# A change to a kernel

A Trainium2 kernel in raw Bass. Each change is traced through the code before it is run; then its result is given, and at the end why.

## The inputs

From the reference program:

~~~python
kernel_name = 'mk_gnn_resnorm_d4_gnn_r16_9bc49c'
~~~

The reference program's inputs, by name, type and shape:

~~~text
x: float32 [3125, 128]
src: int32 [50000]
dst: int32 [50000]
edge_attr_128: float32 [50000, 128]
edge_weight: float32 [50000]
L0_gnn_W1: float32 [128, 128]
L0_gnn_b1: float32 [128]
L0_gnn_W2: float32 [128, 128]
L0_gnn_b2: float32 [128]
L0_gnn_W3: float32 [128, 128]
L0_gnn_b3: float32 [128]
L1_gnn_weight_l: float32 [128, 128]
L1_gnn_weight_r: float32 [128, 128]
L1_gnn_att: float32 [1, 4, 32]
L1_gnn_bias: float32 [128]
L2_gnn_W_f: float32 [384, 128]
L2_gnn_b_f: float32 [128]
L2_gnn_W_s: float32 [384, 128]
L2_gnn_b_s: float32 [128]
L3_gnn_conv_W: float32 [10, 128, 128]
L3_gnn_conv_b: float32 [10, 128]
L3_gnn_ln_g: float32 [10, 128]
L3_gnn_ln_b: float32 [10, 128]
L3_gnn_res_W: float32 [128, 128]
L3_gnn_res_b: float32 [128]
L3_gnn_res_g: float32 [128]
L3_gnn_res_beta: float32 [128]
~~~

## The kernel

This version passes the check below. Parts that the changes do not touch are left out, as marked.

~~~python
import numpy as np
import concourse.bass as bass
from concourse import mybir
F32 = mybir.dt.float32
I32 = mybir.dt.int32
BF16 = mybir.dt.bfloat16
ALU = mybir.AluOpType
ACT = mybir.ActivationFunctionType
AX = mybir.AxisListType
N = 3125
E = 50000
D = 128
T = 125
NS = N // T
G = 6
NG = -(-N // G)
EB = 512
PARTS = 3
# ... lines 19 to 35 left out
    def take(self, name):
        self.taken.append(self.nc.alloc_semaphore(name))
        return self.taken[-1]
# ... lines 39 to 42 left out
    def end(self):
        self.nc.clear_and_free_semaphores(self.taken)
        self.nc.all_engine_barrier()
        self.taken = []
        self.begin(self.c)
def dram_scratch(nc):
    return {
        "edges": nc.dram_tensor("edge_list", [E + 128, 4], F32).ap(),
# ... lines 51 to 53 left out
        "pair_dst": nc.dram_tensor("pair_dst_rows", [KP, 128], BF16).ap(),
        "breaks": nc.dram_tensor("segment_break_rows", [4, KP, 128], BF16).ap(),
        "p_src": nc.dram_tensor("gate_source_rows", [N, 2 * D], F32).ap(),
    }
def constants(nc, c):
    s_c = c["sems"].take("constants_step")
# ... lines 60 to 70 left out
            o.link(nc.gpsimd.tensor_copy(c["ramp"][:, :], ramp_i))
# ... lines 72 to 91 left out
def edge_lanes(nc, c, d, x_src, x_dst, x_w, x, columns):
    from contextlib import ExitStack
    with ExitStack() as ctx:
        def sb(name, shape, dt=F32):
            return ctx.enter_context(nc.sbuf_tensor(name, shape, dt))
        def pb(name, shape, dt=F32):
            return ctx.enter_context(nc.psum_tensor(name, shape, dt))
# ... lines 99 to 118 left out
        first = sb("row_first", [ER, 1])
# ... lines 120 to 137 left out
        left = sb("edges_left", [128, GC])
# ... lines 139 to 145 left out
        p_t = pb("lanes_psum", [128, GC, 4, 128])
# ... lines 147 to 150 left out
         s_lt, s_tab, s_p, s_lx, s_xt, s_xc) = (c["sems"].take("lanes_" + n) for n in names)
        s_row = [c["sems"].take(f"search_row_gathered_{k}") for k in range(GC)]
        s_gl = [c["sems"].take(f"lanes_gathered_{k}") for k in range(GC)]
        s_fix = c["sems"].take("lanes_made_local")
        block = ctx.enter_context(nc.Block())
        @block.sync
        def _(sp):
            sp.dma_start(ei[:, 1, :], x_dst.rearrange("(p c) -> p c", p=ER)).then_inc(s_ld, 16)
            sp.dma_start(ei[:, 0, :], x_src.rearrange("(p c) -> p c", p=ER)).then_inc(s_ls, 16)
            sp.wait_ge(s_pad, 1)
            sp.dma_start(d["edges"][E:E + 128, :], pad[:, :]).then_inc(s_st, 16)
            sp.wait_ge(s_el, 1)
            sp.wait_ge(s_wp, 1)
            sp.dma_start(d["edges"][0:E, :].rearrange("(p c) w -> p (c w)", p=ER), el[:, :, :].rearrange("p c w -> p (c w)")).then_inc(s_st, 16)
        @block.scalar
        def _(act):
            act.dma_start(wi[:, :], x_w.rearrange("(p c) -> p c", p=ER)).then_inc(s_lw, 16)
            act.wait_ge(s_ld, 16)
            act.wait_ge(s_ls, 16)
            act.dma_start(xn.rearrange("p c f -> p (c f)"), x.rearrange("(p c) f -> p (c f)", p=T)).then_inc(s_lx, 16)
            for q in range(NXQ):
                n = min(4, NS - 4 * q)
                act.wait_ge(s_xt, q + 1)
                nc.scalar.copy(c["x_t"][:, :].rearrange("f (p c) -> f c p", c=NS)[:, 4 * q:4 * q + n, :], p_t[:, q % GC, 0:n, 0:T]).then_inc(s_xc, 1)
            for k in range(GC):
                act.wait_ge(s_lt, k + 1)
                nc.scalar.copy(c["lane_words"][:, :, k * 128:(k + 1) * 128], p_t[:, k, 0:3, :]).then_inc(s_tab, 1)
# ... lines 178 to 221 left out
                m = nc.tensor.matmul(p_n[:, k:k + 1], below[:, k * 128:(k + 1) * 128], c["ones"][0:ER, 0:1], start=True, stop=True)
# ... lines 223 to 227 left out
                t = nc.tensor.transpose(p_t[:, s // 4 % GC, s % 4, 0:T], xn[:, s, :], c["ident"][0:T, 0:T])
# ... lines 229 to 237 left out
                m = nc.tensor.matmul(p_s[:, 1, k:GC], c["ones"][:, :], extra[:, 0:GC - k], start=False, stop=k == GC - 1)
# ... lines 239 to 248 left out
                    m = nc.tensor.transpose(p_t[:, k, w, :], lanes[:, k, :, w], c["ident"][:, :])
# ... lines 250 to 306 left out
                i = vec.tensor_scalar(begun[:, k, :], c["ramp"][:, 0:UO], base[:, k:k + 1], None, ALU.is_ge)
# ... lines 308 to 313 left out
def build_adjacency(nc, c, d, stage, ly):
    from contextlib import ExitStack
    with ExitStack() as ctx:
        def sb(name, shape, dt=F32):
            return ctx.enter_context(nc.sbuf_tensor(name, shape, dt))
        CELLS, RING, BANKS, EXTRA_AT = NS * G, 6, 6, 2
# ... lines 320 to 335 left out
        acc = ctx.enter_context(nc.psum_tensor("adjacency_sum", [128, BANKS, 512], F32))
# ... lines 337 to 344 left out
         s_af, s_ao, s_d, s_v, s_in, s_rt, s_n, s_t, s_c) = (c["sems"].take("build_" + n) for n in names)
        s_st = c["adj_stored"]
# ... lines 347 to 350 left out
        block = ctx.enter_context(nc.Block())
# ... lines 352 to 372 left out
                    g.tensor_scalar(xohr[:, 0:T], c["ramp"][:, 0:T], more[:, 0:1], None, ALU.is_equal)
                    wait_alone(pool, c, s_loc, i + 1)
                    g.tensor_scalar(xcell[:, :], c["ramp"][:, 0:CELLS], local[:, 0:1], more[:, 2:3], ALU.is_equal, ALU.mult).then_inc(s_oo, 1)
# ... lines 376 to 396 left out
                    vec.tensor_tensor(ohr[:, k, 0:m, 0:T], c["ramp"][:, 0:T].unsqueeze(1).to_broadcast([128, m, T]),
                                      tab[:, 0, g0:g0 + m].unsqueeze(2).to_broadcast([128, m, T]), ALU.is_equal)
                for q, g in enumerate(u):
                    i = vec.tensor_scalar(cell[:, k, q, :], c["ramp"][:, 0:CELLS], tab[:, 1, g:g + 1], tab[:, 2, g:g + 1], ALU.is_equal, ALU.mult)
# ... lines 401 to 405 left out
                    vec.tensor_scalar(steps[:, :], c["ramp"][0:1, 0:UO], float(EL), float(EL), ALU.mult, ALU.add).then_inc(s_xv, 1)
# ... lines 407 to 471 left out
            def onehots(n):
                b, j, u = units[n]
                k, m = n % RING, len(u)
                at = byact.index(n)
                if at >= 1:
                    act.wait_ge(s_ao, at)
                for q, g in enumerate(u):
                    i = nc.scalar.activation(far[:, q, :], c["ramp"][:, 0:T], ACT.Abs, bias=tab[:, 0, g:g + 1], scale=-1.0)
                i.then_inc(s_af, 1)
                act.wait_ge(s_af, at + 1)
                nc.scalar.activation(ohr[:, k, 0:m, 0:T], far[:, 0:m, :], ACT.Relu, bias=1.0, scale=-1.0).then_inc(s_ao, 1)
# ... lines 483 to 526 left out
    def sb(name, shape, dt=F32):
        return nc.alloc_sbuf_tensor(name, shape, dt)
    return {
        "sems": Semaphores(nc),
        "ramp": sb("ramp", [128, 640]),
        "lane_i": sb("lane_i", [128, 1], I32), "lane": sb("lane", [128, 1]),
        "ones": sb("ones", [128, 128]), "ident": sb("ident", [128, 128]), "mean_w": sb("mean_w", [128, 128]), "center_w": sb("center_w", [128, 128]),
        "pair_src": sb("pair_src", [128, KP], I32), "pair_dst": sb("pair_dst_local", [128, KP]),
# ... lines 535 to 537 left out
        "x_t": sb("x_t", [128, N]), "h_t": sb("h_t", [128, N]),
    }
CW = 500
# ... lines 541 to 544 left out
HEADS, HF = 4, 32
SLOPE = 0.2
LOG_EXP = "natural_log_exp_and_others"
def scope(nc, stack):
    def sb(name, shape, dt=F32):
        return stack.enter_context(nc.sbuf_tensor(name, shape, dt))
    def pb(name, shape, dt=F32):
        return stack.enter_context(nc.psum_tensor(name, shape, dt))
    return sb, pb
# ... lines 554 to 557 left out
PQ = 4
KP = NU + NS - 1
KP += -KP % 32
NPB = KP // PQ
LAYERS_AT = 20
# ... lines 563 to 566 left out
        sb, pb = scope(nc, ctx)
# ... lines 568 to 575 left out
        self.after = sb("pairs_up_to_tile", [NS - 1, 1])
# ... lines 577 to 592 left out
            c["sems"].take("path_" + n) for n in names)
# ... lines 594 to 640 left out
                m = nc.tensor.matmul(ps[0:NS - 1, 0, 0:1], self.below[:, t, :], c["ones"][:, 0:1], start=t == 0, stop=t == UTL - 1)
# ... lines 642 to 644 left out
            nc.tensor.matmul(ps[:, 1, 0:KP], c["ones"][0:NS - 1, :], self.passed[:, :], start=True, stop=True).then_inc(self.s_gr, 1)
# ... lines 646 to 657 left out
                m = nc.tensor.transpose(ps[0:KC, 1, a * 128:(a + 1) * 128], c["pair_dst"][:, a * KC:(a + 1) * KC], c["ident"][:, :])
# ... lines 659 to 661 left out
                nc.tensor.matmul(ps[:, k, 0:KP], self.step[:, w, :], c["pair_dst"][:, :], start=True, stop=False)
                o, i = ((1, KP), (0, KP - 1)) if w == 0 else ((0, KP - 1), (1, KP))
                m = nc.tensor.matmul(ps[:, k, o[0]:o[1]], self.edge[:, w, :], c["pair_dst"][:, i[0]:i[1]], start=False, stop=True)
# ... lines 665 to 670 left out
                    m = nc.tensor.transpose(turned[:, w, a, :], self.differs[:, w, a * KC:(a + 1) * KC], c["ident"][:, :])
# ... lines 672 to 677 left out
                    m = nc.tensor.matmul(turned[0:1, w, a, 0:KC], self.breaks[:, 2 + w, a, e:e + 1], c["ident"][0:KC, 0:KC], start=True, stop=True)
            m.then_inc(self.s_pt, 1)
    def vector(self, dve, n):
        c, ps, vec, breaks = self.c, self.ps, self.nc.vector, self.breaks
# ... lines 682 to 693 left out
            vec.tensor_scalar(self.passed[:, :], c["ramp"][0:NS - 1, 0:KP], self.after[:, 0:1], None, ALU.is_ge).then_inc(self.s_ps, 1)
        if n == 4:
            dve.wait_ge(self.s_gr, 1)
            self.o.link(vec.tensor_tensor(self.unit[:, :], c["ramp"][:, 0:KP], ps[:, 1, 0:KP], ALU.subtract))
# ... lines 698 to 701 left out
            vec.tensor_copy(c["pair_tile"][:, :], ps[0:1, 1, 0:KP])
            vec.tensor_scalar(c["pair_node"][:, :], ps[0:1, 1, 0:KP], float(T), None, ALU.mult)
            self.o.link(vec.tensor_scalar(c["pair_edge"][:, :], self.unit[0:1, :], 128.0, None, ALU.mult))
        if n == 6:
            dve.wait_ge(self.s_pd, 1)
            vec.tensor_tensor(c["pair_dst"][:, :], ps[:, 2, 0:KP], self.shift[:, :], ALU.subtract).then_inc(self.s_dl, 1)
            dve.wait_ge(self.s_pr, 1)
            vec.tensor_copy(c["pair_src"][:, :], ps[:, 0, 0:KP]).then_inc(self.s_dl, 1)
# ... lines 710 to 714 left out
                vec.tensor_tensor(self.differs[:, w, :], ps[:, k, 0:KP], c["pair_dst"][:, :], ALU.not_equal).then_inc(self.s_bm, 1)
# ... lines 716 to 727 left out
SPANS = [(k, min(BW, N - k)) for k in range(0, N, BW)]
READY = [[s for s in range(NS) if k < (s + 1) * T <= k + n] for k, n in SPANS]
# ... lines 730 to 733 left out
FIRST_PARTS = 5
TABLES_AT = 19
class Layers:
    def __init__(self, nc, c, ctx, tag, weights, vectors, norm, ring=None):
        sb, _ = scope(nc, ctx)
        self.c, self.tag, self.norm, self.weights, self.vectors = c, tag, norm, weights, vectors
        self.held = 0 if ring is None else HELD
        self.L = L = len(weights)
        self.nv = len(vectors)
        self.w = sb(tag + "_weights", [128, L, D])
        self.rows = sb(tag + "_vector_rows", [self.nv * L, D])
# ... lines 745 to 752 left out
    def take(self):
        self.s_a = [self.c["sems"].take(f"{self.tag}_adjacency_loaded_{k}") for k in range(2)]
# ... lines 755 to 762 left out
    def load_layer(self, eng, l):
        eng.dma_start(self.w[:, l, :], self.weights[l]).then_inc(self.s_w, 16)
        for r, v in enumerate(self.vectors):
            eng.dma_start(self.rows[r * self.L + l:r * self.L + l + 1, :], v[l].unsqueeze(0)).then_inc(self.s_w, 16)
# ... lines 767 to 876 left out
    def there(self, j):
        return 0 <= j < NSP
# ... lines 879 to 1039 left out
def gcn_layers(nc, c, d, ly, tail, path=None, branch=None, nodes=None, tables=None, head=None):
# ... lines 1041 to 1043 left out
    with ExitStack() as ctx:
        sb, pb = scope(nc, ctx)
        CM, BIAS = BW, 64
# ... lines 1047 to 1093 left out
        def _(pool):
            if path is not None:
                path.pool(pool)
            if branch is not None:
                branch.pool(pool)
# ... lines 1099 to 1111 left out
            def multiply(l, b):
                m = l * NSP + b
                if l >= 1:
                    pe.wait_ge(s_out, (l - 1) * NSP + b + 1)
                if m >= 2:
                    pe.wait_ge(s_hs, m - 1)
                x = c["x_t"] if l == 0 else c["h_t"]
                for j, s in enumerate(READY[b]):
                    i = nc.tensor.matmul(hp[0:T, m % 2, j, :], x[:, s * T:(s + 1) * T], w[:, l, :], start=True, stop=True)
                i.then_inc(s_hm, 1)
# ... lines 1122 to 1225 left out
        def _(dve):
# ... lines 1227 to 1244 left out
            def scale(l, b):
                m = l * NSP + b
                s0, k = READY[b][0], len(READY[b])
# ... lines 1248 to 1295 left out
def four(nc, eng, table, b, top):
    return nc.values_load_multi_w_load_instructions(table[0:1, b * PQ:(b + 1) * PQ], engines=(eng.engine,), min_val=0, max_val=top)[1]
SB = 16
NSB = KP // SB
# ... lines 1300 to 1302 left out
HOLD = BEHIND + 6
def attention(nc, c, d, att, rows, acc, meanwhile):
    from contextlib import ExitStack
    with ExitStack() as ctx:
        sb, pb = scope(nc, ctx)
        HW = HF + 1
        SW = HEADS * HW
        L = PQ * 128
        NL = HEADS * SB
        att_c = sb("att_column", [128, 1])
        att_bd = c["att_by_head"]
        first = sb("superblock_first_node", [T, NSB])
# ... lines 1315 to 1317 left out
        xj = sb("source_rows", [128, HOLD, PQ, D])
        dr = sb("att_node_rows", [T, 4, L], BF16)
        oht = sb("att_node_onehot_t", [T, 2, L], BF16)
        far = sb("node_distance", [128, PQ, T])
        oh = sb("att_node_onehot", [128, 4, PQ, T])
# ... lines 1323 to 1339 left out
        scale = sb("carried_scale", [T, HEADS])
        msg = sb("messages", [128, 2, PQ, HEADS, HW])
        p_z = pb("score_terms_psum", [128, 2, 512])
# ... lines 1343 to 1345 left out
        p_a = pb("pair_sum_psum", [128, 2, 512])
        p_T, p_r, p_c, p_k = p_x[0:NL, 0:128], p_x[0:1, 128:128 + 2 * NL], p_x[0:NL, 384:386], p_x[0:T, 388:388 + HEADS]
# ... lines 1348 to 1353 left out
        s_g = [c["sems"].take(f"att_sources_gathered_{k}") for k in range(HOLD)]
        s_dr = [c["sems"].take(f"att_node_rows_loaded_{k}") for k in range(4)]
        s_bk = [c["sems"].take(f"att_breaks_loaded_{k}") for k in range(3)]
        block = ctx.enter_context(nc.Block())
# ... lines 1358 to 1364 left out
        def _(pool):
            for b in range(NPB):
                if b >= HOLD:
                    pool.wait_ge(s_msg, b - HOLD + 1)
                for q in range(PQ):
                    pool.indirect_dma_start(xj[:, b % HOLD, q, :], None, d["h_r"],
                                            bass.IndirectOffsetOnAxis(ap=c["pair_src"][:, b * PQ + q:b * PQ + q + 1], axis=0)).then_inc(s_g[b % HOLD], 16)
            for b in range(NPB - HOLD, NPB):
                pool.wait_ge(s_g[b % HOLD], 16 * PQ * (b // HOLD + 1))
# ... lines 1374 to 1396 left out
        def _(pe):
# ... lines 1398 to 1441 left out
            def scatter(b):
                pe.wait_ge(s_msg, b + 1)
                pe.wait_ge(s_oh, b + 1)
                if b >= LATE:
                    pe.wait_ge(s_O, PQ * (b - 1))
                elif b >= 1:
                    pe.wait_ge(s_O, PQ * b)
                for q in range(PQ):
                    m = nc.tensor.matmul(sums(b)[0:T, q // 2, (q % 2) * SW:(q % 2 + 1) * SW], oh[:, b % 4, q, :],
                                         msg[:, b % 2, q, :, :].rearrange("p h f -> p (h f)"), start=True, stop=True)
                m.then_inc(s_A, 1)
# ... lines 1453 to 1471 left out
        def _(act):
# ... lines 1473 to 1480 left out
            def onehots(b):
                if b >= 1:
                    act.wait_ge(s_oh, b)
                for q in range(PQ):
                    k = b * PQ + q
                    i = nc.scalar.activation(far[:, q, :], c["ramp"][:, 0:T], ACT.Abs, bias=c["pair_dst"][:, k:k + 1], scale=-1.0)
                i.then_inc(s_far, 1)
                act.wait_ge(s_far, b + 1)
                if b >= 4:
                    act.wait_ge(s_A, b - 3)
                nc.scalar.activation(oh[:, b % 4, :, :], far[:, :, :], ACT.Relu, bias=1.0, scale=-1.0).then_inc(s_oh, 1)
# ... lines 1492 to 1645 left out
class Bridge:
# ... lines 1647 to 1651 left out
        self.s_w, self.s_n = (c["sems"].take("bridge_" + n) for n in ("weights_loaded", "weights_negated"))
    def load(self, eng, nc, w_f, w_s, b_f, b_s, att_bias):
        for t in range(2):
            eng.dma_start(self.w[:, t, 0:D], w_f[t * D:(t + 1) * D, :]).then_inc(self.s_w, 16)
            eng.dma_start(self.w[:, t, D:2 * D], w_s[t * D:(t + 1) * D, :]).then_inc(self.s_w, 16)
        eng.dma_start(self.bias[:, 0:D], b_f.unsqueeze(0).to_broadcast([T, D])).then_inc(self.s_w, 16)
        eng.dma_start(self.bias[:, D:2 * D], b_s.unsqueeze(0).to_broadcast([T, D])).then_inc(self.s_w, 16)
        with nc.allow_non_contiguous_dma(reason="one value to a partition"):
# ... lines 1660 to 1698 stand in the diff
                s0, n = GROUPS[g]
                pe.wait_ge(s_y, g + 1)
                if g >= 1:
                    pe.wait_ge(s_t, g)
                for k in range(n):
                    m = nc.tensor.transpose(p_t[:, k, 0:T], y[:, g % 2, k, :], c["ident"][0:T, 0:T])
                m.then_inc(s_tt, 1)
            def center(g):
                cols = GROUPS[g][1] * T
                pe.wait_ge(s_t, g + 1)
                if g >= 2:
                    pe.wait_ge(s_o, g - 1)
                nc.tensor.matmul(p_c[:, g % 2, 0:cols], c["center_w"][:, :], t[:, g % 2, 0:cols], start=True, stop=True).then_inc(s_c, 1)
            def variance(g):
# ... lines 1713 to 1740 stand in the diff
            def squares(g):
                cols = GROUPS[g][1] * T
                act.wait_ge(s_c, g + 1)
                if g >= 2:
                    act.wait_ge(s_o, g - 1)
                nc.scalar.activation(sq[:, g % 2, 0:cols], p_c[:, g % 2, 0:cols], ACT.Square).then_inc(s_sq, 1)
# ... lines 1747 to 1779 stand in the diff
            vec.memset(eps[:, :], EPS).then_inc(s_e, 1)
            def normed(g):
                s0, n = GROUPS[g]
                a = acc[:, 0, s0:s0 + n, :].rearrange("r s (h f) -> r s h f", h=HEADS)
                vec.tensor_tensor(acc[:, 0, s0:s0 + n, :], acc[:, 0, s0:s0 + n, :], acc[:, 1, s0:s0 + n, :], ALU.add).then_inc(s_sm, 1)
                dve.wait_ge(s_sm, g + 1)
                vec.tensor_scalar(den[:, g % 2, 0:n, :], a[:, :, :, HF:HW].rearrange("r s h o -> r s (h o)"), 1e-16, None, ALU.max).then_inc(s_sg, 1)
                dve.wait_ge(s_sg, g + 1)
# ... lines 1788 to 1793 left out
            def added(g):
                s0, n = GROUPS[g]
                dve.wait_ge(s_tt, g + 1)
                if g >= 2:
                    dve.wait_ge(s_c, g - 1)
                vec.scalar_tensor_tensor(t[:, g % 2, 0:n * T].rearrange("f (s r) -> f s r", r=T), p_t[:, 0:n, 0:T], br.att_bias[:, 0:1],
                                         c["x_t"][:, s0 * T:(s0 + n) * T].rearrange("f (s r) -> f s r", r=T), ALU.add, ALU.add).then_inc(s_t, 1)
            def scaled(g):
# ... lines 1802 to 1973 stand in the diff
                    dve.wait_ge(s_z, b - 1)
                vec.tensor_scalar(oht[:, b % 2, :], dr[:, b % 4, :], c["lane"][0:T, 0:1], None, ALU.is_equal).then_inc(s_oht, 1)
                if b >= 4:
                    dve.wait_ge(s_A, b - 3)
                vec.tensor_tensor(oh[:, b % 4, :, :], c["ramp"][:, 0:T].unsqueeze(1).to_broadcast([128, PQ, T]),
                                  c["pair_dst"][:, b * PQ:(b + 1) * PQ].unsqueeze(2).to_broadcast([128, PQ, T]), ALU.is_equal).then_inc(s_oh, 1)
            def add(b):
# ... lines 1981 to 1985 left out
            def softplus(b):
# ... lines 1987 to 1990 left out
            def message(b):
                dve.wait_ge(s_gt, b + 1)
                dve.wait_ge(s_oh, b + 1)
                if b >= 2:
                    dve.wait_ge(s_A, b - 1)
                vec.tensor_tensor(msg[:, b % 2, :, :], gt[:, :, :], sp_[:, :, D:W], ALU.mult).then_inc(s_msg, 1)
            def merge(b):
                node = four(nc, dve, c["pair_node"], b, N - T)
# ... lines 1999 to 2005 stand in the diff
                    if DONE[j] == b:
                        dve.wait_ge(s_O, PQ * (b + 1))
# ... lines 2008 to 2015 stand in the diff
                    softplus(b - 1)
                if b + 2 < NPB:
                    onehots(b + 2)
                if b >= 1:
                    message(b - 1)
                if b + 1 < NPB:
                    add(b + 1)
# ... lines 2023 to 2027 left out
def graph_network(nc, a, out):
# ... lines 2029 to 2035 left out
    L = a["L3_gnn_conv_W"].shape[0]
    deep = {n: [a["L3_gnn_" + n][l] for l in range(L)] for n in ("conv_W", "conv_b", "ln_g", "ln_b")}
    layers, middle = ExitStack(), ExitStack()
    lz = Layers(nc, c, layers, "deep", deep["conv_W"] + [a["L3_gnn_res_W"]], [deep["conv_b"] + [a["L3_gnn_res_b"]], deep["ln_g"] + [a["L3_gnn_res_g"]],
                                                                              deep["ln_b"] + [a["L3_gnn_res_beta"]]], True)
    near = middle.enter_context(nc.sbuf_tensor("near_room", [128, PARTS * NS * D // 2], F32))
    rows = near[0:T, :].bitcast(BF16).rearrange("r (p s f) -> r p s f", p=PARTS, s=NS)
    with ExitStack() as held:
# ... lines 2044 to 2046 left out
        ly = Layers(nc, c, held, "gcn", [a[f"L0_gnn_W{i}"] for i in (1, 2, 3)], [[a[f"L0_gnn_b{i}"] for i in (1, 2, 3)]], False, columns)
# ... lines 2048 to 2062 left out
        gcn_layers(nc, c, d, ly, norm, path=path, tables=TablesTail(nc, c, d, held, norm, (a["L1_gnn_weight_l"], a["L1_gnn_weight_r"]), rows, near, path))
    c["sems"].end()
    wf, ws = a["L2_gnn_W_f"], a["L2_gnn_W_s"]
    with middle:
        sb, _ = scope(nc, middle)
        wide = sb("wide_room", [128, 2 * NS * HEADS * (HF + 1)])
        acc = wide[0:T, :].rearrange("r (w s f) -> r w s f", w=2, s=NS)
        br = Bridge(nc, c, middle)
# ... lines 2071 to 2080 stand in the diff
        branch = Residual(nc, c, ctx, L)
        gcn_layers(nc, c, d, lz, None, branch=branch, nodes=NodesNorm(nc, c, ctx, branch.sum, out), head=NormHead(nc, c, "norm2"))
_INS = ['x', 'src', 'dst', 'edge_attr_128', 'edge_weight', 'L0_gnn_W1', 'L0_gnn_b1', 'L0_gnn_W2', 'L0_gnn_b2', 'L0_gnn_W3', 'L0_gnn_b3',
        'L1_gnn_weight_l', 'L1_gnn_weight_r', 'L1_gnn_att', 'L1_gnn_bias', 'L2_gnn_W_f', 'L2_gnn_b_f', 'L2_gnn_W_s', 'L2_gnn_b_s',
        'L3_gnn_conv_W', 'L3_gnn_conv_b', 'L3_gnn_ln_g', 'L3_gnn_ln_b', 'L3_gnn_res_W', 'L3_gnn_res_b', 'L3_gnn_res_g', 'L3_gnn_res_beta']
def kernel(**inputs):
    import numpy as _np
    import concourse.bacc as _bacc
# ... lines 2089 to 2092 left out
    for name in _INS:
        a = _np.ascontiguousarray(inputs[name])
        if name == 'edge_attr_128':
            rows = _np.zeros((E + EB, D), a.dtype)
# ... lines 2097 to 2104 left out
~~~

## The check

Each version is built for the chip and then run in the instruction-level simulator with its race detector on. The run must end, and the outputs must be finite and agree with the reference within bounds. A version can fail by a data race, a semaphore race, a deadlock, NaN or inf, wrong values, a read of memory that it has not written, or a refusal by the build. The simulator fills memory that was never written with NaN and refuses most reads of bytes that still belong to an earlier tile. The race detector takes semaphore waits and drains, with what follows from them, as order. Queue order serves between TensorE's matmuls and transposes, except in the row-tile case below; on another engine it does not order a compute instruction's write after an earlier compute instruction's read, whatever the distance. It also counts as data races, when nothing orders them, two engines on one PSUM bank and 32-partition quadrant, reads included; two matmuls from different row tiles of one tiling mode into one bank and quadrant; and two Pool instructions in which different Q7 cores both read or both write the same 16 partitions, the cores being counted from each operand's start partition. A wait on an engine's compute instruction covers its earlier compute instructions. Most reads of SBUF or PSUM bytes last written under another tensor's name are refused, padding included.

## Change 1, to the kernel above

~~~diff
--- before.py
+++ after.py
@@ -1660,39 +1660,100 @@
             eng.dma_start(self.att_bias[:, :], att_bias.unsqueeze(1)).then_inc(self.s_w, 16)
     LOADS = 16 * 7
 GROUPS = [(s, min(4, NS - s)) for s in range(0, NS, 4)]
-def bridge(nc, c, d, br, acc, rows):
+def bridge_and_gate(nc, c, d, br, acc, rows, ea, w_f, w_s, ly, room):
     from contextlib import ExitStack
     with ExitStack() as ctx:
         sb, pb = scope(nc, ctx)
         HW, W, NG_ = HF + 1, 2 * D, len(GROUPS)
+        near, wide = room
+        out = near[0:T, 0:2 * 4 * W].rearrange("r (k s f) -> r k s f", k=2, s=4)
+        y = near[0:T, 8 * W:8 * W + 8 * D].rearrange("r (k s f) -> r k s f", k=2, s=4)
+        t = near[:, 8 * W + 8 * D:8 * W + 8 * D + 2 * CW].rearrange("f (k c) -> f k c", k=2)
+        we = sb("edge_weights", [128, W])
+        xj = near[:, 0:4 * PQ * W].rearrange("p (k q f) -> p k q f", k=4, q=PQ)
+        e_n = sb("edge_features", [128, 4, PQ, D])
+        e_t = sb("edge_features_t", [128, 2, PQ * 128])
+        dr = sb("gate_node_rows", [T, 4, PQ * 128], BF16)
+        oh = sb("gate_node_onehot", [128, 4, PQ, T])
+        oht = sb("gate_node_onehot_t", [T, 2, PQ * 128], BF16)
+        z = wide[:, N:N + 2 * PQ * W].rearrange("p (k q f) -> p k q f", k=2, q=PQ)
+        lg = sb("gate_core_log", [128, 2, PQ, W])
+        sp_ = sb("gate_core_softplus", [128, PQ, W])
+        gt = sb("gate", [128, PQ, D])
+        msg = sb("gate_messages", [128, 2, PQ, D])
+        odd = wide[:, 0:N]
         den = sb("weight_sum", [T, 2, 4, HEADS])
         inv = sb("weight_sum_inverse", [T, 2, 4, HEADS])
-        y = sb("attention_rows", [T, 2, 4, D])
-        t = sb("norm1_sum", [128, 2, CW])
         sq = sb("norm1_squares", [128, 2, CW])
         eps = sb("norm1_eps", [128, 1])
-        full = sb("gate_target_full", [T, 3, 4, W])
-        out = sb("gate_source_stage", [T, 2, 4, W])
-        p_t = pb("attention_turned", [128, 4, 128])
-        p_c = pb("norm1_centred", [128, 2, 512])
-        p_v = pb("norm1_variance", [128, 512])
-        p_m = pb("gate_tables_psum", [T, 2, 4, W])
+        left = sb("gate_target_rest", [T, 3, 4, W])
+        banks = pb("gate_banks", [128, 8, 512])
+        p_t = banks[:, 0, :].rearrange("f (k r) -> f k r", k=4)
+        p_v = banks[:, 1, :]
+        p_c = banks[:, 2:4, :]
+        p_src = banks[0:T, 4:6, :].rearrange("r a (b f) -> r (a b) f", b=2)
+        p_tgt = [banks[0:T, k:k + 2, :].rearrange("r a (b f) -> r (a b) f", b=2) for k in (6, 4, 2)]
+        p_e = banks[:, 0:2, :]
+        p_z = banks[:, 2:6, :].rearrange("p (k a) c -> p k a c", k=2)
+        p_a = banks[:, 6:8, :]
         names = ("eps_ready", "halves_added", "sums_guarded", "sums_inverse", "tiles_normed", "tiles_turned", "sum_ready", "centred", "squares_ready", "variance_ready",
-                 "log_ready", "deviation_ready", "out", "targets_multiplied", "sources_multiplied", "targets_biased", "sources_copied")
-        (s_e, s_sm, s_sg, s_si, s_y, s_tt, s_t, s_c, s_sq, s_vr, s_ln, s_dv, s_o, s_mt, s_ms, s_f, s_sc) = (c["sems"].take("bridge_" + n) for n in names)
-        s_p = [c["sems"].take(f"bridge_part_{k}_ready") for k in range(PARTS)]
-        s_r = [c["sems"].take(f"bridge_rest_{k}_ready") for k in range(PARTS - 1)]
+                 "log_ready", "deviation_ready", "out", "targets_multiplied", "sources_multiplied", "sources_copied", "first_part", "rest", "second_part", "third_part")
+        (s_e, s_sm, s_sg, s_si, s_y, s_tt, s_t, s_c, s_sq, s_vr, s_l1, s_dv, s_o, s_mt, s_ms, s_sc, s_p0, s_r, s_p1, s_p2) = (
+            c["sems"].take("bridge_" + n) for n in names)
         s_st = [c["sems"].take(f"bridge_sources_stored_{k}") for k in range(2)]
+        names = ("weights_loaded", "weights_negated", "sums_cleared", "onehot", "onehot_t", "edge_t", "edge_t_copied",
+                 "core_sum", "core_sum_read", "core_abs", "core_exp", "log", "softplus", "gate", "messages", "pair_sums", "node_sums", "columns_summed")
+        (s_w, s_wn, s_cl, s_oh, s_oht, s_eT, s_et, s_z, s_zr, s_ab, s_ex, s_ln, s_sp, s_gt, s_msg, s_A, s_O, s_fin) = (
+            c["sems"].take("gate_" + n) for n in names)
+        s_g = [c["sems"].take(f"gate_sources_gathered_{k}") for k in range(4)]
+        s_ed = [c["sems"].take(f"gate_edges_loaded_{k}") for k in range(4)]
+        s_dr = [c["sems"].take(f"gate_node_rows_loaded_{k}") for k in range(4)]
         block = ctx.enter_context(nc.Block())
         def there(g):
             return 0 <= g < NG_
+        @block.gpsimd
+        def _(pool):
+            nc.gpsimd.memset(c["h_t"][:, :], 0.0).then_inc(s_cl, 1)
+            pool.wait_ge(s_y, NG_)
+            nc.gpsimd.memset(odd[:, :], 0.0).then_inc(s_cl, 1)
+            for k in range(2):
+                pool.wait_ge(s_st[k], 16 * len(range(k, NG_, 2)))
+            for b in range(NPB):
+                if b >= 4:
+                    pool.wait_ge(s_zr, b - 3)
+                for q in range(PQ):
+                    pool.indirect_dma_start(xj[:, b % 4, q, :], None, d["p_src"],
+                                            bass.IndirectOffsetOnAxis(ap=c["pair_src"][:, b * PQ + q:b * PQ + q + 1], axis=0)).then_inc(s_g[b % 4], 16)
+            for b in range(NPB - 4, NPB):
+                pool.wait_ge(s_g[b % 4], 16 * PQ * (b // 4 + 1))
         @block.sync
         def _(sp):
+            def edges(b):
+                k = b % 4
+                if b >= 4:
+                    sp.wait_ge(s_oht, b - 3)
+                sp.dma_start(dr[:, k, :], d["pair_dst"][b * PQ:(b + 1) * PQ, :].rearrange("k e -> (k e)").unsqueeze(0).to_broadcast([T, PQ * 128])
+                             ).then_inc(s_dr[k], 16)
+                first = four(nc, sp, c["pair_edge"], b, E + EB - 128)
+                if b >= 4:
+                    sp.wait_ge(s_eT, b - 3)
+                for q in range(PQ):
+                    sp.dma_start(e_n[:, k, q, :], ea[bass.ds(first[q], 128), :]).then_inc(s_ed[k], 16)
+            sp.dma_start(we[:, 0:D], w_f[2 * D:3 * D, :]).then_inc(s_w, 16)
+            sp.dma_start(we[:, D:W], w_s[2 * D:3 * D, :]).then_inc(s_w, 16)
+            for b in range(4):
+                edges(b)
             for g, (s0, n) in enumerate(GROUPS):
                 sp.wait_ge(s_sc, g + 1)
                 sp.dma_start(d["p_src"][s0 * T:(s0 + n) * T, :].rearrange("(s r) f -> r s f", r=T), out[:, g % 2, 0:n, :]).then_inc(s_st[g % 2], 16)
-            for k in range(2):
-                sp.wait_ge(s_st[k], 16 * len(range(k, NG_, 2)))
+            for b in range(4, NPB):
+                edges(b)
+                if 0 <= b - LAYERS_AT < ly.L:
+                    ly.load_layer(sp, b - LAYERS_AT)
+            sp.wait_ge(ly.s_w, ly.loads)
+            for b in range(NPB - 4, NPB):
+                sp.wait_ge(s_ed[b % 4], 16 * PQ * (b // 4 + 1))
+                sp.wait_ge(s_dr[b % 4], 16 * (b // 4 + 1))
         @block.tensor
         def _(pe):
             def turn(g):
@@ -1713,28 +1774,84 @@
                 cols = GROUPS[g][1] * T
                 pe.wait_ge(s_sq, g + 1)
                 if g >= 1:
-                    pe.wait_ge(s_ln, g)
+                    pe.wait_ge(s_l1, g)
                 nc.tensor.matmul(p_v[:, 0:cols], c["mean_w"][:, :], sq[:, g % 2, 0:cols], start=True, stop=True).then_inc(s_vr, 1)
-            def multiply(g):
+            def sources(g):
                 s0, n = GROUPS[g]
                 pe.wait_ge(s_o, g + 1)
-                for w, (done, read) in enumerate(((s_ms, s_sc), (s_mt, s_f))):
-                    if g >= 1:
-                        pe.wait_ge(read, g)
-                    for k in range(n):
-                        m = nc.tensor.matmul(p_m[:, 1 - w, k, :], c["x_t"][:, (s0 + k) * T:(s0 + k + 1) * T], br.w[:, 1 - w, :], start=True, stop=True)
-                    m.then_inc(done, 1)
+                if g >= 1:
+                    pe.wait_ge(s_sc, g)
+                for k in range(n):
+                    m = nc.tensor.matmul(p_src[:, k, :], c["x_t"][:, (s0 + k) * T:(s0 + k + 1) * T], br.w[:, 1, :], start=True, stop=True)
+                m.then_inc(s_ms, 1)
+            def targets(g):
+                s0, n = GROUPS[g]
+                pe.wait_ge(s_o, g + 1)
+                if g == 1:
+                    pe.wait_ge(s_sc, NG_)
+                if g == 2:
+                    pe.wait_ge(s_o, NG_)
+                if g >= 3:
+                    pe.wait_ge(s_r, g - 2)
+                for k in range(n):
+                    nc.tensor.matmul(p_tgt[g % 3][:, k, :], c["ones"][0:1, 0:T], br.bias[0:1, :], start=True, stop=False)
+                    m = nc.tensor.matmul(p_tgt[g % 3][:, k, :], c["x_t"][:, (s0 + k) * T:(s0 + k + 1) * T], br.w[:, 0, :], start=False, stop=True)
+                m.then_inc(s_mt, 1)
+            def transposes(b):
+                pe.wait_ge(s_ed[b % 4], 16 * PQ * (b // 4 + 1))
+                if b >= 2:
+                    pe.wait_ge(s_et, b - 1)
+                for q in range(PQ):
+                    m = nc.tensor.transpose(p_e[:, b % 2, q * 128:(q + 1) * 128], e_n[:, b % 4, q, :], c["ident"][:, :])
+                m.then_inc(s_eT, 1)
+            def core(b):
+                tile = four(nc, pe, c["pair_tile"], b, NS - 1)
+                pe.wait_ge(s_et, b + 1)
+                pe.wait_ge(s_oht, b + 1)
+                if b >= 2:
+                    pe.wait_ge(s_zr, b - 1)
+                for q in range(PQ):
+                    o = p_z[:, b % 2, q // 2, (q % 2) * W:(q % 2 + 1) * W]
+                    nc.tensor.matmul(o, e_t[:, b % 2, q * 128:(q + 1) * 128], we[:, :], start=True, stop=False)
+                    for p in range(PARTS):
+                        m = nc.tensor.matmul(o, oht[:, b % 2, q * 128:(q + 1) * 128], rows[:, p, bass.ds(tile[q], 1), :].rearrange("r o f -> r (o f)"),
+                                             start=False, stop=p == PARTS - 1)
+                m.then_inc(s_z, 1)
+            def scatter(b):
+                pe.wait_ge(s_msg, b + 1)
+                if b >= 2:
+                    pe.wait_ge(s_O, PQ * (b - 1))
+                for q in range(PQ):
+                    m = nc.tensor.matmul(p_a[:, b % 2, q * T:(q + 1) * T], msg[:, b % 2, q, :], oh[:, b % 4, q, :], start=True, stop=True)
+                m.then_inc(s_A, 1)
             pe.wait_ge(br.s_n, 2)
             turn(0)
             for i in range(NG_ + 2):
                 if there(i):
                     center(i)
                 if there(i - 2):
-                    multiply(i - 2)
+                    sources(i - 2)
                 if there(i + 1):
                     turn(i + 1)
                 if there(i):
                     variance(i)
+                if i == NG_:
+                    targets(0)
+            pe.wait_ge(s_wn, 1)
+            transposes(0)
+            transposes(1)
+            for g in range(1, NG_):
+                targets(g)
+            pe.wait_ge(s_p2, NG_)
+            core(0)
+            for b in range(NPB):
+                if b + 1 < NPB:
+                    core(b + 1)
+                if b + 2 < NPB:
+                    transposes(b + 2)
+                if b >= 1:
+                    scatter(b - 1)
+            scatter(NPB - 1)
         @block.scalar
         def _(act):
             nc.scalar.preload_act_table_set(LOG_EXP)
@@ -1747,33 +1864,62 @@
             def deviation(g):
                 cols = GROUPS[g][1] * T
                 act.wait_ge(s_vr, g + 1)
-                nc.scalar.activation(sq[:, g % 2, 0:cols], p_v[:, 0:cols], ACT.Ln, bias=eps[:, 0:1]).then_inc(s_ln, 1)
-                act.wait_ge(s_ln, g + 1)
+                nc.scalar.activation(sq[:, g % 2, 0:cols], p_v[:, 0:cols], ACT.Ln, bias=eps[:, 0:1]).then_inc(s_l1, 1)
+                act.wait_ge(s_l1, g + 1)
                 nc.scalar.activation(sq[:, g % 2, 0:cols], sq[:, g % 2, 0:cols], ACT.Exp, scale=-0.5).then_inc(s_dv, 1)
-            def sources(g):
+            def copy_sources(g):
                 n = GROUPS[g][1]
                 act.wait_ge(s_ms, g + 1)
                 if g >= 2:
                     act.wait_ge(s_st[g % 2], g // 2 * 16)
-                nc.scalar.copy(out[:, g % 2, 0:n, :], p_m[:, 1, 0:n, :]).then_inc(s_sc, 1)
-            def part(p, g):
+                nc.scalar.copy(out[:, g % 2, 0:n, :], p_src[:, 0:n, :]).then_inc(s_sc, 1)
+            def first_part(g):
                 s0, n = GROUPS[g]
-                act.wait_ge(s_f if p == 0 else s_r[p - 1], g + 1)
-                nc.scalar.copy(rows[:, p, s0:s0 + n, :], full[:, g % 3, 0:n, :]).then_inc(s_p[p], 1)
+                act.wait_ge(s_mt, g + 1)
+                nc.scalar.copy(rows[:, 0, s0:s0 + n, :], p_tgt[g % 3][:, 0:n, :]).then_inc(s_p0, 1)
+            def second_part(g):
+                s0, n = GROUPS[g]
+                act.wait_ge(s_r, g + 1)
+                nc.scalar.copy(rows[:, 1, s0:s0 + n, :], left[:, g % 3, 0:n, :]).then_inc(s_p1, 1)
+            def copy_edges(b):
+                act.wait_ge(s_eT, b + 1)
+                if b >= 2:
+                    act.wait_ge(s_z, b - 1)
+                nc.scalar.copy(e_t[:, b % 2, :], p_e[:, b % 2, :]).then_inc(s_et, 1)
+            def gate(b):
+                act.wait_ge(s_sp, b + 1)
+                if b >= 1:
+                    act.wait_ge(s_msg, b)
+                nc.scalar.activation(gt[:, :, :], sp_[:, :, 0:D], ACT.Exp, scale=-1.0).then_inc(s_gt, 1)
             act.wait_ge(s_e, 1)
-            for i in range(NG_ + 5):
-                if there(i - 3):
-                    part(0, i - 3)
+            for i in range(NG_ + 2):
                 if there(i):
                     squares(i)
-                if there(i - 4):
-                    part(1, i - 4)
-                if there(i - 5):
-                    part(2, i - 5)
                 if there(i - 2):
-                    sources(i - 2)
+                    copy_sources(i - 2)
                 if there(i):
                     deviation(i)
+            first_part(0)
+            copy_edges(0)
+            copy_edges(1)
+            for g in range(1, NG_ + 1):
+                if there(g):
+                    first_part(g)
+                second_part(g - 1)
+            for b in range(NPB):
+                act.wait_ge(s_zr, b + 1)
+                if b >= 2:
+                    act.wait_ge(s_sp, b - 1)
+                nc.scalar.activation(lg[:, b % 2, :, :], z[:, b % 2, :, :], ACT.Abs).then_inc(s_ab, 1)
+                if b >= 1:
+                    gate(b - 1)
+                act.wait_ge(s_ab, b + 1)
+                nc.scalar.activation(lg[:, b % 2, :, :], lg[:, b % 2, :, :], ACT.Exp, scale=-1.0).then_inc(s_ex, 1)
+                act.wait_ge(s_ex, b + 1)
+                nc.scalar.activation(lg[:, b % 2, :, :], lg[:, b % 2, :, :], ACT.Ln, bias=1.0).then_inc(s_ln, 1)
+                if b + 2 < NPB:
+                    copy_edges(b + 2)
+            gate(NPB - 1)
         @block.vector
         def _(dve):
             vec = nc.vector
@@ -1802,172 +1948,16 @@
                 s0, n = GROUPS[g]
                 dve.wait_ge(s_dv, g + 1)
                 vec.tensor_tensor(c["x_t"][:, s0 * T:(s0 + n) * T], p_c[:, g % 2, 0:n * T], sq[:, g % 2, 0:n * T], ALU.mult).then_inc(s_o, 1)
-            def biased(g):
-                n = GROUPS[g][1]
-                dve.wait_ge(s_mt, g + 1)
+            def rest(g):
+                s0, n = GROUPS[g]
+                dve.wait_ge(s_p0, g + 1)
                 if g >= 3:
-                    dve.wait_ge(s_p[2], g - 2)
-                vec.tensor_tensor(full[:, g % 3, 0:n, :], p_m[:, 0, 0:n, :], br.bias[:, :].unsqueeze(1).to_broadcast([T, n, W]), ALU.add).then_inc(s_f, 1)
-            def rest(p, g):
+                    dve.wait_ge(s_p2, g - 2)
+                vec.tensor_tensor(left[:, g % 3, 0:n, :], p_tgt[g % 3][:, 0:n, :], rows[:, 0, s0:s0 + n, :], ALU.subtract).then_inc(s_r, 1)
+            def third_part(g):
                 s0, n = GROUPS[g]
-                dve.wait_ge(s_p[p], g + 1)
-                vec.tensor_tensor(full[:, g % 3, 0:n, :], full[:, g % 3, 0:n, :], rows[:, p, s0:s0 + n, :], ALU.subtract).then_inc(s_r[p], 1)
-            normed(0)
-            dve.wait_ge(br.s_w, br.LOADS)
-            vec.tensor_scalar(br.w[:, :, 0:D], br.w[:, :, 0:D], -1.0, None, ALU.mult).then_inc(br.s_n, 1)
-            vec.tensor_scalar(br.bias[:, 0:D], br.bias[:, 0:D], -1.0, None, ALU.mult).then_inc(br.s_n, 1)
-            normed(1)
-            for i in range(NG_ + 5):
-                if there(i):
-                    added(i)
-                if there(i - 1):
-                    scaled(i - 1)
-                if there(i - 3):
-                    rest(0, i - 3)
-                if there(i + 2):
-                    normed(i + 2)
-                if there(i - 4):
-                    rest(1, i - 4)
-                if there(i - 2):
-                    biased(i - 2)
-def gated_conv(nc, c, d, ea, w_f, w_s, rows, ly, room):
-    from contextlib import ExitStack
-    with ExitStack() as ctx:
-        sb, pb = scope(nc, ctx)
-        W = 2 * D
-        we = sb("edge_weights", [128, W])
-        near, wide = room
-        xj = near[:, 0:4 * PQ * W].rearrange("p (k q f) -> p k q f", k=4, q=PQ)
-        e_n = sb("edge_features", [128, 4, PQ, D])
-        e_t = sb("edge_features_t", [128, 2, PQ * 128])
-        dr = sb("gate_node_rows", [T, 4, PQ * 128], BF16)
-        oh = sb("gate_node_onehot", [128, 4, PQ, T])
-        oht = sb("gate_node_onehot_t", [T, 2, PQ * 128], BF16)
-        z = wide[:, N:N + 2 * PQ * W].rearrange("p (k q f) -> p k q f", k=2, q=PQ)
-        lg = sb("gate_core_log", [128, 2, PQ, W])
-        sp_ = sb("gate_core_softplus", [128, PQ, W])
-        gt = sb("gate", [128, PQ, D])
-        msg = sb("gate_messages", [128, 2, PQ, D])
-        odd = wide[:, 0:N]
-        p_e = pb("edge_t_psum", [128, 2, PQ * 128])
-        p_z = pb("gate_core_psum", [128, 2, 2, 512])
-        p_a = pb("gate_sum_psum", [128, 2, 512])
-        names = ("weights_loaded", "weights_negated", "sums_cleared", "onehot", "onehot_t", "edge_t", "edge_t_copied",
-                 "core_sum", "core_sum_read", "core_abs", "core_exp", "log", "softplus", "gate", "messages", "pair_sums", "node_sums", "columns_summed")
-        (s_w, s_wn, s_cl, s_oh, s_oht, s_eT, s_et, s_z, s_zr, s_ab, s_ex, s_ln, s_sp, s_gt, s_msg, s_A, s_O, s_fin) = (
-            c["sems"].take("gate_" + n) for n in names)
-        s_g = [c["sems"].take(f"gate_sources_gathered_{k}") for k in range(4)]
-        s_e = [c["sems"].take(f"gate_edges_loaded_{k}") for k in range(4)]
-        s_dr = [c["sems"].take(f"gate_node_rows_loaded_{k}") for k in range(4)]
-        block = ctx.enter_context(nc.Block())
-        @block.gpsimd
-        def _(pool):
-            for b in range(NPB):
-                if b >= 4:
-                    pool.wait_ge(s_zr, b - 3)
-                for q in range(PQ):
-                    pool.indirect_dma_start(xj[:, b % 4, q, :], None, d["p_src"],
-                                            bass.IndirectOffsetOnAxis(ap=c["pair_src"][:, b * PQ + q:b * PQ + q + 1], axis=0)).then_inc(s_g[b % 4], 16)
-            for b in range(NPB - 4, NPB):
-                pool.wait_ge(s_g[b % 4], 16 * PQ * (b // 4 + 1))
-        @block.sync
-        def _(sp):
-            sp.dma_start(we[:, 0:D], w_f[2 * D:3 * D, :]).then_inc(s_w, 16)
-            sp.dma_start(we[:, D:W], w_s[2 * D:3 * D, :]).then_inc(s_w, 16)
-            for b in range(NPB):
-                k = b % 4
-                if b >= 4:
-                    sp.wait_ge(s_oht, b - 3)
-                sp.dma_start(dr[:, k, :], d["pair_dst"][b * PQ:(b + 1) * PQ, :].rearrange("k e -> (k e)").unsqueeze(0).to_broadcast([T, PQ * 128])
-                             ).then_inc(s_dr[k], 16)
-                first = four(nc, sp, c["pair_edge"], b, E + EB - 128)
-                if b >= 4:
-                    sp.wait_ge(s_eT, b - 3)
-                for q in range(PQ):
-                    sp.dma_start(e_n[:, k, q, :], ea[bass.ds(first[q], 128), :]).then_inc(s_e[k], 16)
-                if 0 <= b - LAYERS_AT < ly.L:
-                    ly.load_layer(sp, b - LAYERS_AT)
-            sp.wait_ge(ly.s_w, ly.loads)
-            for b in range(NPB - 4, NPB):
-                sp.wait_ge(s_e[b % 4], 16 * PQ * (b // 4 + 1))
-                sp.wait_ge(s_dr[b % 4], 16 * (b // 4 + 1))
-        @block.tensor
-        def _(pe):
-            def transposes(b):
-                pe.wait_ge(s_e[b % 4], 16 * PQ * (b // 4 + 1))
-                if b >= 2:
-                    pe.wait_ge(s_et, b - 1)
-                for q in range(PQ):
-                    m = nc.tensor.transpose(p_e[:, b % 2, q * 128:(q + 1) * 128], e_n[:, b % 4, q, :], c["ident"][:, :])
-                m.then_inc(s_eT, 1)
-            def core(b):
-                tile = four(nc, pe, c["pair_tile"], b, NS - 1)
-                pe.wait_ge(s_et, b + 1)
-                pe.wait_ge(s_oht, b + 1)
-                if b >= 2:
-                    pe.wait_ge(s_zr, b - 1)
-                for q in range(PQ):
-                    o = p_z[:, b % 2, q // 2, (q % 2) * W:(q % 2 + 1) * W]
-                    nc.tensor.matmul(o, e_t[:, b % 2, q * 128:(q + 1) * 128], we[:, :], start=True, stop=False)
-                    for p in range(PARTS):
-                        m = nc.tensor.matmul(o, oht[:, b % 2, q * 128:(q + 1) * 128], rows[:, p, bass.ds(tile[q], 1), :].rearrange("r o f -> r (o f)"),
-                                             start=False, stop=p == PARTS - 1)
-                m.then_inc(s_z, 1)
-            def scatter(b):
-                pe.wait_ge(s_msg, b + 1)
-                if b >= 2:
-                    pe.wait_ge(s_O, PQ * (b - 1))
-                for q in range(PQ):
-                    m = nc.tensor.matmul(p_a[:, b % 2, q * T:(q + 1) * T], msg[:, b % 2, q, :], oh[:, b % 4, q, :], start=True, stop=True)
-                m.then_inc(s_A, 1)
-            pe.wait_ge(s_wn, 1)
-            transposes(0)
-            transposes(1)
-            core(0)
-            for b in range(NPB):
-                if b + 1 < NPB:
-                    core(b + 1)
-                if b + 2 < NPB:
-                    transposes(b + 2)
-                if b >= 1:
-                    scatter(b - 1)
-            scatter(NPB - 1)
-        @block.scalar
-        def _(act):
-            nc.scalar.preload_act_table_set(LOG_EXP)
-            def copy_edges(b):
-                act.wait_ge(s_eT, b + 1)
-                if b >= 2:
-                    act.wait_ge(s_z, b - 1)
-                nc.scalar.copy(e_t[:, b % 2, :], p_e[:, b % 2, :]).then_inc(s_et, 1)
-            def gate(b):
-                act.wait_ge(s_sp, b + 1)
-                if b >= 1:
-                    act.wait_ge(s_msg, b)
-                nc.scalar.activation(gt[:, :, :], sp_[:, :, 0:D], ACT.Exp, scale=-1.0).then_inc(s_gt, 1)
-            copy_edges(0)
-            copy_edges(1)
-            nc.scalar.activation(c["h_t"][:, :], c["ramp"][:, 0:1].to_broadcast([128, N]), ACT.Copy, scale=0.0)
-            nc.scalar.activation(odd[:, :], c["ramp"][:, 0:1].to_broadcast([128, N]), ACT.Copy, scale=0.0).then_inc(s_cl, 1)
-            for b in range(NPB):
-                act.wait_ge(s_zr, b + 1)
-                if b >= 2:
-                    act.wait_ge(s_sp, b - 1)
-                nc.scalar.activation(lg[:, b % 2, :, :], z[:, b % 2, :, :], ACT.Abs).then_inc(s_ab, 1)
-                if b >= 1:
-                    gate(b - 1)
-                act.wait_ge(s_ab, b + 1)
-                nc.scalar.activation(lg[:, b % 2, :, :], lg[:, b % 2, :, :], ACT.Exp, scale=-1.0).then_inc(s_ex, 1)
-                act.wait_ge(s_ex, b + 1)
-                nc.scalar.activation(lg[:, b % 2, :, :], lg[:, b % 2, :, :], ACT.Ln, bias=1.0).then_inc(s_ln, 1)
-                if b + 2 < NPB:
-                    copy_edges(b + 2)
-            gate(NPB - 1)
-        @block.vector
-        def _(dve):
-            vec = nc.vector
-            dve.wait_ge(s_w, 32)
-            vec.tensor_scalar(we[:, 0:D], we[:, 0:D], -1.0, None, ALU.mult).then_inc(s_wn, 1)
+                dve.wait_ge(s_p1, g + 1)
+                vec.tensor_tensor(rows[:, 2, s0:s0 + n, :], left[:, g % 3, 0:n, :], rows[:, 1, s0:s0 + n, :], ALU.subtract).then_inc(s_p2, 1)
             def onehots(b):
                 dve.wait_ge(s_dr[b % 4], 16 * (b // 4 + 1))
                 if b >= 2:
@@ -1999,7 +1989,7 @@
                 dve.wait_ge(s_A, b + 1)
                 for q in range(PQ):
                     k = b * PQ + q
-                    dve.wait_ge(s_O, k - 1) if k >= 2 else dve.wait_ge(s_cl, 1)
+                    dve.wait_ge(s_O, k - 1) if k >= 2 else dve.wait_ge(s_cl, 2)
                     o = (odd if q % 2 else c["h_t"])[:, bass.ds(node[q], T)]
                     vec.tensor_tensor(o, o, p_a[:, b % 2, q * T:(q + 1) * T], ALU.add).then_inc(s_O, 1)
                 for j, (c0, n) in enumerate(SPANS):
@@ -2008,8 +1998,28 @@
                         cols = slice(c0, c0 + n)
                         vec.tensor_tensor(c["h_t"][:, cols], c["h_t"][:, cols], odd[:, cols], ALU.add).then_inc(s_fin, 1)
                         dve.wait_ge(s_fin, j + 1)
-            onehots(0)
-            onehots(1)
+            normed(0)
+            dve.wait_ge(br.s_w, br.LOADS)
+            vec.tensor_scalar(br.w[:, :, 0:D], br.w[:, :, 0:D], -1.0, None, ALU.mult).then_inc(br.s_n, 1)
+            vec.tensor_scalar(br.bias[:, 0:D], br.bias[:, 0:D], -1.0, None, ALU.mult).then_inc(br.s_n, 1)
+            normed(1)
+            for i in range(NG_ + 1):
+                if there(i):
+                    added(i)
+                if there(i - 1):
+                    scaled(i - 1)
+                if there(i + 2):
+                    normed(i + 2)
+                if i == 3:
+                    dve.wait_ge(s_w, 32)
+                    vec.tensor_scalar(we[:, 0:D], we[:, 0:D], -1.0, None, ALU.mult).then_inc(s_wn, 1)
+                if i in (4, 5):
+                    onehots(i - 4)
+            for g in range(NG_ + 1):
+                if there(g):
+                    rest(g)
+                if there(g - 1):
+                    third_part(g - 1)
             add(0)
             for b in range(NPB):
                 if b >= 1:
@@ -2071,10 +2081,8 @@
         attention(nc, c, d, a["L1_gnn_att"], rows, acc,
                   lambda sp: br.load(sp, nc, wf, ws, a["L2_gnn_b_f"], a["L2_gnn_b_s"], a["L1_gnn_bias"]))
         target = sb("gate_target_rows", [T, PARTS, NS, 2 * D], BF16)
-        bridge(nc, c, d, br, acc, target)
-        c["sems"].end()
         lz.take_weights()
-        gated_conv(nc, c, d, a["edge_attr_128"], wf, ws, target, lz, (near, wide))
+        bridge_and_gate(nc, c, d, br, acc, target, a["edge_attr_128"], wf, ws, lz, (near, wide))
     c["sems"].end()
     with layers as ctx:
         lz.make_ring(nc, ctx)
~~~

### Trace

1. Diff inventory, in order.
   - Head: `bridge` and `gated_conv` become `bridge_and_gate`. `out`, `y`, `t` move into `near`. `full` becomes `left`. One PSUM tensor `banks` [128, 8, 512] replaces all PSUM tensors. Semaphores are renamed (`s_l1`, `s_p0`, `s_r`, `s_p1`, `s_p2`, `s_ed`).
   - Pool: memsets of `h_t` and `odd` (`s_cl`), then gathers. SP: `edges(0..3)`, stores, `edges(4..)`.
   - PE: `multiply` splits into `sources` and `targets`, with a bias matmul. Gate work follows.
   - ACT: `first_part`, `second_part`, and the zeroing activations go.
   - DVE: `rest`, `third_part`, `s_cl` waited to 2, setup interleaved.
   - Caller: one call, no `c["sems"].end()` between, `take_weights` earlier.

2. Shapes and names. `near` holds 3*25*128/2 = 4800 words. `out` is 0..2048, `y` 2048..3072, `t` 3072..4072, and `xj` 0..4096. `wide` holds 6600 words: `odd` 0..3125, `z` 3125..5173. All fit. The first list has 20 names for 20 variables, the second 18 for 18. The old `s_ln` use is now `s_l1`, and the gate's log keeps `s_ln`; `s_e` stays the eps semaphore.

3. Space. NU is about 391, so KP = 416 and NPB = 104. The new scope takes we 1024, e_n 8192, e_t 4096, dr 4096, oh 8000, oht 2048, lg 8192, sp_ 4096, gt 2048, msg 4096, sq 4000, left 12288 and about 300 more: near 62.5 KB. near, wide and target add 84 KB, visible constants about 38 KB, Bridge and Layers several KB. That is near 193 KB against about 213 KB (208 KiB). Some allocations are left out, and they must fit in the about 20 KB that remain. PSUM is exactly eight banks. The visible semaphores, 22 + 30 beside attention's, stay below the 256 on the core, of which some are reserved.

4. May `xj` overwrite `out`, `y` or `t` while they are in use? NG_ = 7. Pool waits `s_st[0]` >= 64 (g = 0, 2, 4, 6) and `s_st[1]` >= 48. Every store has then landed, so `out` is free and `p_src` is written. The last store follows `s_sc` = 7, hence `s_ms` = 7, hence `sources(6)`, which follows `center(6)` and `turn(6)` on PE. Reads of `t` and `y` are finished. This closes for slots 0 to 3; later slots wait on `s_zr`.

5. May `odd` be cleared under `acc`? Pool waits `s_y` >= 7, and `s_y` marks the end of a `normed` call (its last lines are left out). PE also waits for `s_y` 7 in `turn(6)` before `core(0)`, so DVE's write of `z` after `s_z` is ordered behind the `acc` reads. The `h_t` memset comes at once; no printed line of the first half reads `h_t`. `merge` waits `s_cl` >= 2 at k = 0 and 1, covering both memsets.

6. PSUM reuse at the turn from norm to gate.
   - Bank 0: `transposes(0)` follows `center(6)`, which waited `s_t` 7, so `added(6)` has read `p_t`.
   - Bank 1: `sources(6)` waited `s_o` 7, from `scaled(6)`, which waited `s_dv` 7 after the Ln read of `p_v`.
   - Banks 6, 7: `targets(0)` is their first user.
   - Banks 4, 5: `targets(1)` waits `s_sc` 7.
   - Banks 2, 3: `targets(2)` waits `s_o` 7, behind the last square as well.

7. Ring of three. `targets(3)` waits `s_r` >= 1: `rest(0)` has read banks 6, 7, and it followed `first_part(0)` through `s_p0`. `targets(4)` waits 2 for banks 4, 5; `targets(6)` waits 4, which is `rest(3)`, for banks 6, 7. ACT and DVE never read one bank together: `rest(g)` waits `s_p0` g+1, while `first_part(g+1)` is in other banks. `core(0)` waits `s_p2` >= 7, after every `rest`, so banks 2 to 7 are free for `p_z` and `p_a`.

8. Does the bias matmul break accumulation? `start=True` on ones[0:1, 0:T] by bias[0:1, :] writes 125 x 256, then a K=128 matmul adds with `start=False`. The next k in the same bank clears bits only after the previous group has closed, and the Trainium skill's PSUM page says that clearing leaves data. The columns are disjoint. The two matmuls run in different tiling modes, both from row 0, so they are not two row tiles of one mode. `br.s_n` >= 2 covers the negated bias. Operands are fp32 in SBUF: legal.

9. Split parts. rows0 = bf16(full), left = full - rows0, rows1 = bf16(left), rows2 = bf16(left - rows1). The same decomposition results. `rest(3)` waits `s_p2` 1, that is `third_part(0)`, itself behind `second_part(0)` by `s_p1`. RAW on `left` at DVE runs through `s_r` and `s_p1`. No slot is overwritten early.

10. Could the three engines wait in a ring? DVE i=0 added(0), i=1 added(1)/scaled(0)/normed(3), i=2 added(2) needs `s_c` 1. PE i=2 center(2) needs `s_t` 3 and `s_o` 1, both available; sources(0) needs `s_o` 1. ACT copy_sources(2) needs `s_st[0]` 16; SP reaches stores after `edges(0..3)`, which have no waits. DVE i=3 waits `s_w` 32, loaded first on SP; i=4, 5 make `onehots(0)` and `(1)` from loaded `dr` slots. i=7 gives scaled(6); PE i=8 runs sources(6).

11. Second half. PE `transposes(0)`, `(1)` need `s_wn` and `s_ed` 64, both met. ACT `first_part(0)` needs `s_mt` 1 (PE i=7), then the edge copies. For g=1..7 ACT does first_part(g), second_part(g-1); DVE does rest(g), third_part(g-1). `targets(3)` needs only `rest(0)`. SP `edges(4)` needs `s_oht` 1 and `s_eT` 1, both earlier. `add(0)` needs `core(0)` and the gathers. No cycle appears.

12. Removed code and DVE neighbours. Dropping `biased` takes away `s_mt` waits. Does `inv` or `den` lose its order? `normed(g)` comes after `added(g-2)`, whose `s_tt` wait follows `turn(g-2)` and `s_y` g-1, so the old slot's reads are done. `load_layer` at b = 20 onward lies in range(4, 104), and `ly.s_w` is waited. `s_st` completion is waited by Pool. The dropped `end()` leaves nothing reused, since new semaphores are allocated.

13. Weighing. No fault was followed to a failure. The riskiest new access is the gather into `xj` over `t` and `y`, closed by `pool.wait_ge(s_st[k], ...)`. Next are the shared banks, closed by `pe.wait_ge(s_p2, NG_)`. Residual doubt lies in unprinted allocations and lines. The forecast is a pass.

Verdict before the run: it passes the check (chance of passing: 83 in 100).

### Result

The version passed the check. It also gave the right result on a Trainium2 chip.

## Why change 1 passed

A near version failed with a data race:

~~~text
RaceCondition: Single-core race (core 0)
WRITE(gate_target_rest) without proper synchronization with prior op READ(gate_target_rest) which is DVE instruction #1989, but this WRITE is only synchronized with DVE instructions through #1987.
Prior Instruction I-57916 : DVE TensorTensor wait:S[bridge_second_part]>=1 out=[dt.bfloat16@gate_target_rows_set+12800:[[19200, 125], [1, 1024]]] in=[dt.float32@gate_target_rest_set:[[2048, 125], [1, 1024]], dt.bfloat16@gate_target_rows_set+6400:[[19200, 125], [1, 1024]]] op=AluOpType.subtract  update:S[bridge_third_part]++1
[cut]
~~~

From that version to this one:

~~~diff
--- before.py
+++ after.py
@@ -1687,5 +1687,5 @@
         sq = sb("norm1_squares", [128, 2, CW])
         eps = sb("norm1_eps", [128, 1])
-        left = sb("gate_target_rest", [T, 2, 4, W])
+        left = sb("gate_target_rest", [T, 3, 4, W])
         banks = pb("gate_banks", [128, 8, 512])
         p_t = banks[:, 0, :].rearrange("f (k r) -> f k r", k=4)
@@ -1881,5 +1881,5 @@
                 s0, n = GROUPS[g]
                 act.wait_ge(s_r, g + 1)
-                nc.scalar.copy(rows[:, 1, s0:s0 + n, :], left[:, g % 2, 0:n, :]).then_inc(s_p1, 1)
+                nc.scalar.copy(rows[:, 1, s0:s0 + n, :], left[:, g % 3, 0:n, :]).then_inc(s_p1, 1)
             def copy_edges(b):
                 act.wait_ge(s_eT, b + 1)
@@ -1952,9 +1952,11 @@
                 s0, n = GROUPS[g]
                 dve.wait_ge(s_p0, g + 1)
-                vec.tensor_tensor(left[:, g % 2, 0:n, :], p_tgt[g % 3][:, 0:n, :], rows[:, 0, s0:s0 + n, :], ALU.subtract).then_inc(s_r, 1)
+                if g >= 3:
+                    dve.wait_ge(s_p2, g - 2)
+                vec.tensor_tensor(left[:, g % 3, 0:n, :], p_tgt[g % 3][:, 0:n, :], rows[:, 0, s0:s0 + n, :], ALU.subtract).then_inc(s_r, 1)
             def third_part(g):
                 s0, n = GROUPS[g]
                 dve.wait_ge(s_p1, g + 1)
-                vec.tensor_tensor(rows[:, 2, s0:s0 + n, :], left[:, g % 2, 0:n, :], rows[:, 1, s0:s0 + n, :], ALU.subtract).then_inc(s_p2, 1)
+                vec.tensor_tensor(rows[:, 2, s0:s0 + n, :], left[:, g % 3, 0:n, :], rows[:, 1, s0:s0 + n, :], ALU.subtract).then_inc(s_p2, 1)
             def onehots(b):
                 dve.wait_ge(s_dr[b % 4], 16 * (b // 4 + 1))
~~~

The place most easily broken is the ring `left`, whose slots DVE both fills in `rest` and reads in `third_part`. The check's rule decides it: on an engine other than TensorE, queue order does not order a compute instruction's write after an earlier compute instruction's read. Each `rest(g)` therefore needs a wait that covers the `third_part` which last read its slot.

In this version slot `g % 3` was last read by `third_part(g - 3)`, the (g-2)th increment of `s_p2`. The lines `if g >= 3:` and `dve.wait_ge(s_p2, g - 2)` stand directly before the write. `rest(3)` waits for 1, and `rest(6)` waits for 4, which is `third_part(3)`.

The near version had two slots and no `s_p2` wait in `rest`. Its message names the read: the instruction that waits `bridge_second_part` >= 1 and increments `bridge_third_part`, at slot offset 0, which is `third_part(0)`. The write is not printed in full; it is likely `rest(2)`, since 2 % 2 = 0. It waited only `s_p0` >= 3, an ACT count that PE and ACT can reach without `third_part(0)`. DVE was known complete only through #1987, and the read is #1989.

The third slot alone would not order the reuse; the wait does. The extra slot lets that wait name an older `third_part`.

The trace in hindsight. The forecast was right. The deciding step is 9, but its printed reason is thin: "`rest(3)` waits `s_p2` 1, that is `third_part(0)`" is the line that orders the slot's reuse, and it holds for `rest(4)` to `rest(6)` with 2 to 4.

Step 12 says that `normed(g)` comes after `added(g-2)`; the loop bears this out, since `normed(i + 2)` follows `added(i)`. 

Steps 3 and 5 rested on left-out lines: the full space total, and the end of `normed`. The result settles both doubts, and the bias matmul of step 8.

To carry over. When a ring in SBUF is filled and later read by the same VectorE queue, check that each refill follows a wait that covers the last read of that slot, or an explicit drain; here the third slot alone does not order it under this checker.
